# A change to a kernel

A Trainium2 kernel in raw Bass for eight cores. Each change is traced through the code before it is run; then its result is given, and at the end why.

## The inputs

From the reference program:

~~~python
kernel_name = 'mk_adaln_d1_jaxref_r8_4d2b70'
~~~

The reference program's inputs, by name, type and shape, before any split over the cores:

~~~text
L0_attn_x: float32 [8, 512, 128]
L0_attn_Wqkv: float32 [384, 128]
L0_attn_Wg: float32 [16, 128]
L0_attn_bg: float32 [16]
L0_attn_Wb: float32 [16, 128]
L0_attn_bb: float32 [16]
L0_attn_Wout: float32 [128, 128]
L0_ffn_norm1_w: float32 [128]
L0_ffn_norm2_w: float32 [128]
L0_ffn_wq: float32 [128, 128]
L0_ffn_wk: float32 [128, 128]
L0_ffn_wv: float32 [128, 128]
L0_ffn_wo: float32 [128, 128]
L0_ffn_router_w: float32 [128, 8]
L0_ffn_sh_gate: float32 [128, 256]
L0_ffn_sh_up: float32 [128, 256]
L0_ffn_sh_down: float32 [256, 128]
L0_ffn_e_gate: float32 [8, 128, 256]
L0_ffn_e_up: float32 [8, 128, 256]
L0_ffn_e_down: float32 [8, 256, 128]
L0_c: float32 [8, 128]
L0_wmod: float32 [128, 768]
~~~

## The kernel

This version passes the check below. Parts that the changes do not touch are left out, as marked.

~~~python
from contextlib import ExitStack
import concourse.bass as bass
from concourse import mybir
F32 = mybir.dt.float32
BF16 = mybir.dt.bfloat16
F32R = mybir.dt.float32r
ALU = mybir.AluOpType
ACT = mybir.ActivationFunctionType
AX = mybir.AxisListType.X
AXY = mybir.AxisListType.XY
P = 128
def adaln_block(nc, x, c, wmod, w_in, w_out, biases, w_attn, w_rout, norms, w_experts, out):
    T, D = x.shape
    H = (w_in.shape[1] - 3 * D) // 2
    DH = D // H
# ... lines 16 to 18 left out
    NF = FF // P
    NE = E + 1
    LN_EPS, RMS_EPS, L2_EPS = 1e-5, 1e-6, 1e-12
    SCALE = float(DH) ** -0.5
    assert D == P and NT * P == T
    NSEG = P // H
    L = T // NSEG
    C = DH
    N = L // C
    R = 2 * DH
    HALF = N // 2
    WARM_START = 14
# ... lines 31 to 40 stand in the diff
    KPART = (0, 1, 2, 0, 1, 0)
    ROWS = DH * len(QPART)
    MROWS = 3
    NP = H // 2
    HT, TPH = T // 2, NT // 2
    NU = 2 * TPH
    PLACED = 3
    GP = 3
    GC = DH + 1
    NM = NE * NF
    LAG = 8
    NGU = 4
# ... lines 53 to 57 left out
    with top:
        def sem(name):
            return top.enter_context(nc.semaphore(name))
        def sb(name, shape, dt=F32, stack=top):
            return stack.enter_context(nc.sbuf_tensor(name, shape, dt))
        psum = top.enter_context(nc.psum_tensor("psum", [P, 8, 512], F32))
        def bank(i):
            return psum[:, i, :]
        x_tok = sb("x_tok", [P, NT, D])
        rows = sb("rows", [P, 4, D])
        ident = sb("ident", [P, P])
# ... lines 69 to 102 left out
        s_gates = sem("modulation_guarded")
        s_cols = sem("modulation_columns")
        s_stats = sem("ln_statistics")
        s_var = sem("ln_variances")
        s_rstd = sem("roots")
        s_xn = sem("x_normalised")
        s_xnT = sem("x_transposed")
        s_hT = sem("h_modulated")
        s_proj = sem("projected")
        s_qkv_act = sem("projection_out_act")
        s_qkv_dve = sem("projection_out_dve")
        s_lanes = sem("lanes_transposed")
# ... lines 115 to 126 stand in the diff
        s_qss = sem("q_squares_summed")
        s_kk = sem("key_products")
        s_kks = sem("key_products_summed")
        s_lm = sem("late_columns_scaled")
# ... lines 131 to 136 stand in the diff
        s_rhs = sem("pool_right_hand_sides")
        s_wz = sem("chunk_rows_solved")
        s_tb = sem("transfer_products")
        s_vz = sem("value_right_hand_sides")
        s_tbs = sem("transfers_summed")
        s_tbo = sem("transfers_out")
        s_qg = sem("q_decayed")
        s_pp = sem("output_factor_products")
        s_pps = sem("output_factors_summed")
        s_py = sem("output_factors_out")
        s_state = sem("states")
        s_op = sem("output_products")
# ... lines 149 to 163 left out
        s_vch = sem("vector_chain")
# ... lines 165 to 167 left out
        with ExitStack() as gdn:
            def gb(name, shape, dt=F32):
                return sb(name, shape, dt, gdn)
            c_col = gb("c_col", [P, 1])
            c_silu = gb("c_silu", [P, 1])
            c_wide = gb("c_wide", [P, P])
            wmod_sb = gb("wmod_sb", [P, 6 * D])
            bias_sb = gb("bias_sb", [P, 2])
            scale_shift = gb("scale_shift", [P, 2])
            gb_sign = gb("gb_sign", [P, 1])
            xn = gb("xn", [P, NT, D])
            hT = gb("hT", [P, T])
            PPS = sum(N * (C - j) * R for j in range(C))
            early = gb("projections_then_products", [P, PPS])
            qkv = early[0:L, 0:3 * NSEG * D].rearrange("p (s g d) -> p s g d", s=3, g=NSEG)
            gates = early[0:L, 3 * NSEG * D:3 * NSEG * D + 2 * NSEG * H].rearrange("p (s g h) -> p s g h", s=2, g=NSEG)
            pp, at = [], 0
            for j in range(C):
                size = N * (C - j) * R
                pp.append(early[:, at:at + size].rearrange("p (n i r) -> p n i r", n=N, r=R))
                at += size
            sq = gb("sq", [P, 2, DH, L])
# ... lines 190 to 201 stand in the diff
            kd = gb("kd", [P, N, C, DH])
            qg = gb("qg", [P, N, C, DH])
            gdiag = gb("gdiag", [P, N, DH, R])
            amp = gb("amp", [P, DH, N, C, C])
            oprod = amp[:, :, :, :, :].rearrange("p d n i j -> p (d n i j)")[:, 0:NO * C * R * DH].rearrange("p (b k i r) -> p b k i r", b=NO, i=C, r=R)
            tb = gb("tb", [P, 2, C, HALF, DH, R])
            TB = C * HALF * R * DH
            tb0 = tb[:, 0].rearrange("p i n k r -> p (i n k r)")
            o16 = tb0[:, 0:L * R].rearrange("p (t r) -> p t r", r=R)
            tok16 = tb0[0:L, L * R:L * R + 2 * NSEG * D].rearrange("p (i s h d) -> p i s h d", i=2, s=NSEG, h=H)
            rT = tb0[:, L * R + 2 * NSEG * D:L * R + 2 * NSEG * D + T]
            tb1 = tb[:, 1].rearrange("p i n k r -> p (i n k r)")
            SS, SD = (NSEG - 1) * DH * DH, (NSEG - 1) * D
            bpick = tb1[:, 0:SS].rearrange("p (s j k) -> p s j k", j=DH, k=DH)
            mseg = tb1[:, SS:2 * SS].rearrange("p (s j k) -> p s j k", j=DH, k=DH)
            sx = tb1[:, 2 * SS:2 * SS + SD].rearrange("p (s h k) -> p s h k", h=H, k=DH)
            sbd = tb1[:, 2 * SS + SD:2 * SS + 2 * SD].rearrange("p (s c) -> p s c", c=D)
            assert L * R + 2 * NSEG * D + T <= TB and 2 * SS + 2 * SD <= TB
            py = gb("py", [P, N, C, R])
# ... lines 221 to 232 stand in the diff
            rep = gb("rep", [P, NSEG, H, DH])
            head_mask = gb("head_mask", [P, H])
            row_mask = gb("row_mask", [P, DH])
            cprod = gb("cprod", [P, NSEG - 1, DH, DH + 1])
            start = gb("start", [P, NSEG, DH])
        ffn = top.enter_context(ExitStack())
        def fb(name, shape, dt=F32):
            return sb(name, shape, dt, ffn)
        qs = fb("qs", [P, NP, T], BF16)
        ks = fb("ks", [P, NP, T], BF16)
        w_hi = fb("w_hi", [P, NE, 2 * FF], F32R)
        w_lo = fb("w_lo", [P, NE, 2 * FF], F32R)
# ... lines 245 to 260 left out
        after = ex[:, :, :, :].rearrange("p b k t -> p (b k t)")
# ... lines 262 to 446 left out
        def _(sp):
# ... lines 448 to 454 left out
            sp.dma_start(norm_w[:, :], norms).then_inc(s_wf, 16)
# ... lines 456 to 458 left out
            def store(i, first, n, part, broadcast, ready, value):
                sp.wait_ge(ready, value)
                src = parts[PLACED * 2 * DH:P, i, part:part + 1, :] if broadcast else parts[PLACED * 2 * DH:P, i, part:part + n, :]
                if broadcast and n > 1:
                    src = src.broadcast_to([P - PLACED * 2 * DH, n, T])
# ... lines 464 to 498 left out
        def _(pool):
            done = [0]
            def link(ins):
                done[0] += 1
                ins.then_inc(s_pch, 1)
                pool.wait_ge(s_pch, done[0])
            link(pool.memset(ident[:, :], 0.0))
            link(pool.affine_select(out=ident[:, :], in_=ident[:, :], compare_op=ALU.not_equal, fill=1.0, base=0,
                                    pattern=[[-1, P]], channel_multiplier=1))
            pool.sem_inc(s_ident, 1)
# ... lines 509 to 517 left out
                link(pool.tensor_tensor(above[:, 0:n], src, eps_wide[:, small, 0:n], ALU.add))
                pool.tensor_tensor(dst, above[:, 0:n], minus_half[:, 0:n], ALU.pow).then_inc(s_to, 1)
            root(s_var, NT, mv[:, :, 1], 0, rstd[:, :], s_rstd)
            link(pool.memset(head_mask[:, :], 1.0))
            link(pool.affine_select(out=head_mask[:, :], in_=head_mask[:, :], compare_op=ALU.is_ge, fill=0.0, base=0,
                                    pattern=[[-DH, H]], channel_multiplier=1))
            link(pool.affine_select(out=head_mask[:, :], in_=head_mask[:, :], compare_op=ALU.is_ge, fill=0.0, base=DH - 1,
                                    pattern=[[DH, H]], channel_multiplier=-1))
            link(pool.memset(gdiag[:, :, :, :], 0.0))
            link(pool.memset(sprod[:, 1:N, DH:R, :, DH:DH + 1], 0.0))
            link(pool.tensor_copy(rep[:, :, :, :], ident[:, :].rearrange("p (s h) -> p s h", s=NSEG).unsqueeze(3).broadcast_to([P, NSEG, H, DH])))
            pool.sem_inc(s_mask, 1)
            pool.wait_ge(s_gates, 1)
# ... lines 531 to 556 stand in the diff
                                   am[:, :, j:C, j:j + 1].broadcast_to([P, N, C - j, R]), ALU.mult).then_inc(s_pp, 1)
            link(pool.memset(place[:, :, :, :, :], 0.0))
            heads = ident[:, 0:PLACED * 2 * DH].rearrange("p (j g d) -> p j g d", g=2, d=DH)
            for i, plan in enumerate((QPART, KPART)):
                for r, part in enumerate(plan):
                    dst = place[:, i, part].rearrange("p j (g c) -> p j g c", g=2)[:, :, :, r:ROWS:len(QPART)]
                    pool.tensor_copy(dst, heads).then_inc(s_place, 1)
            for n in range(1, N):
                pool.wait_ge(s_py, 1 + n // HALF)
                pool.wait_ge(s_state, n)
                if n > NO:
                    pool.wait_ge(s_ops_step, n - NO)
                pool.tensor_tensor(oprod[:, n % NO], py[:, n, :, DH:R].rearrange("p i k -> p k i").unsqueeze(3).broadcast_to([P, DH, C, R]),
                                   sh[:, n].rearrange("p r k -> p k r").unsqueeze(2).broadcast_to([P, DH, C, R]), ALU.mult).then_inc(s_op, 1)
# ... lines 571 to 578 left out
            pool.sem_inc(s_rows_set, 1)
# ... lines 580 to 607 left out
            for kind, a, b in order:
# ... lines 609 to 617 left out
                elif kind == "block_residual":
                    mine = slice(a * TPH, (a + 1) * TPH)
                    pool.wait_ge(s_x3, (a + 1) * TPH)
                    link(pool.tensor_tensor(t512[:, mine, :], x3[:, mine, :], rows[:, 3, :].unsqueeze(1).broadcast_to([P, TPH, D]), ALU.mult))
# ... lines 622 to 625 left out
        def _(act):
# ... lines 627 to 633 left out
            act.activation(hT[:, :], bank(2), ACT.Identity, scale=scale_shift[:, 1:2], bias=scale_shift[:, 0:1]).then_inc(s_hT, 1)
            act.wait_ge(s_mod, 2)
            act.activation(rows[:, :, :].rearrange("p j d -> p (j d)"), bank(0), ACT.Copy).then_inc(s_rows, 1)
            act.activation(pause[:, :], scale_shift[:, 0:1], ACT.Sigmoid)
            act.wait_ge(s_gproj, 1)
            act.activation(gates[:, :, :, :].rearrange("p s g h -> p g s h"),
                           psum[0:L, NSEG - 1, 0:NSEG * 2 * H].rearrange("p (g s h) -> p g s h", g=NSEG, s=2), ACT.Copy).then_inc(s_graw, 1)
            act.wait_ge(s_glanes, 1)
            for i in range(2):
                act.activation(gl[:, i, :], bank(6)[:, i * L:(i + 1) * L], ACT.Sigmoid, bias=bias_sb[:, i:i + 1]).then_inc(s_gates_out, 1)
            for g in (0, 2):
                act.wait_ge(s_proj, g + 1)
# ... lines 646 to 666 stand in the diff
                at = f * HALF
                if f == 0:
                    act.activation(sh[:, 1], src[:, 0].rearrange("p k r -> p r k"), ACT.Copy).then_inc(s_tbo, 1)
                lo = 1 - f
                act.activation(sprod[:, at + lo:at + HALF, 0:DH, :, DH], src[:, lo:, :, 0:DH].rearrange("p n k r -> p n r k"), ACT.Copy).then_inc(s_tbo, 1)
                act.wait_ge(s_pps, f + 1)
                act.activation(py[:, at:at + HALF].rearrange("p n i r -> p (n i r)"), bank(2 + f), ACT.Copy).then_inc(s_py, 1)
            act.wait_ge(s_ops_step, HALF - 1)
            act.activation(o16[:, 0:L // 2, :].rearrange("p t r -> p (t r)"), bank(4), ACT.Copy).then_inc(s_o16, 1)
            act.wait_ge(s_ends, 1)
            act.activation(mseg[:, :, :, :].rearrange("p s j k -> p s (j k)"),
                           psum[:, 6:8, :].rearrange("p b (s c) -> p (b s) c", c=P)[:, 0:NSEG - 1, DH * DH:P], ACT.Copy).then_inc(s_mseg, 1)
            act.wait_ge(s_ops_step, N - 1)
            act.activation(o16[:, L // 2:L, :].rearrange("p t r -> p (t r)"), bank(5), ACT.Copy).then_inc(s_o16, 1)
            def by_token_out(turn, g):
                act.wait_ge(s_t1, turn + 1)
                dst = tok16[:, g // 2, :, :, 4 * (g % 2):4 * (g % 2) + 4].rearrange("t s h r -> t r (s h)")
                act.activation(dst, psum[0:L, g, :].rearrange("t (r c) -> t r c", r=4), ACT.Copy).then_inc(s_tok, 1)
# ... lines 685 to 687 left out
            act.activation(rT[:, :], bank(6), ACT.Copy).then_inc(s_rT, 1)
            act.wait_ge(s_sxT, 1)
            act.activation(sbd[:, 0:4].rearrange("p s c -> p (s c)"), bank(4), ACT.Copy).then_inc(s_sbd_act, 1)
            act.wait_ge(s_op_all, 1)
            act.activation(oT[:, :], bank(7), ACT.Copy).then_inc(s_oT, 1)
            for i in range(2):
                act.wait_ge(s_stats2, 2 * i + 2)
                act.activation(x_tok[:, 2 * i:2 * i + 2, :].rearrange("p t d -> p (t d)"), bank(4 + i)[:, 0:2 * D], ACT.Copy).then_inc(s_x1, 1)
            act.wait_ge(s_wf, 16 * NWF)
            act.activation(norm_w[:, :], norm_w[:, :], ACT.Copy, scale=float(D) ** 0.5).then_inc(s_normw, 1)
            act.wait_ge(s_normw, 1)
            for tt in range(NT):
                act.wait_ge(s_xf, tt + 1)
                act.activation(t512[:, tt, :], xf[:, tt, :], ACT.Square, accum_out=sums[:, tt:tt + 1]).then_inc(s_rms, 1)
            act.activation(pause[:, :], eps_wide[:, 0, 0:1], ACT.Exp)
            act.wait_ge(s_xrT, 2)
            act.activation(hTf[:, 0:T // 2], bank(6)[:, 0:T // 2], ACT.Copy, scale=norm_w[:, 0:1]).then_inc(s_hTf, 1)
            for i in range(2):
                act.wait_ge(s_qk, i + 1)
                act.activation(parts[:, i, 0, :], bank(3 + i), ACT.Copy).then_inc(s_p1, 1)
            for i in range(2):
                act.wait_ge(s_rest, i + 1)
                act.activation(parts[:, i, 1, :], rest[:, i, :], ACT.Copy).then_inc(s_p2, 1)
            def placed_q(p):
                u = ("place_q", p, 0)
                act.wait_ge(s_ring, place_of[u] + 1)
                act.activation(qs[:, p, :], ring_bank(u), ACT.Copy).then_inc(s_rel_act, 1)
# ... lines 715 to 719 left out
            def maxima_out(w):
# ... lines 721 to 724 left out
                act.activation(mrows[:, w % 2, :], ring_bank(u)[:, 0:HT], ACT.Copy).then_inc(s_rel_act, 1)
# ... lines 726 to 730 left out
            def weighted(g):
# ... lines 732 to 736 left out
                act.activation(ct[:, g % 2, :], bank(7)[:, 0:HT], ACT.Copy).then_inc(s_ct, 1)
            def weights_high(e):
                act.wait_ge(s_we[e % 2], 16 * (e // 2 + 1))
                act.activation(w_hi[:, e, :], w_raw[:, e % 2, :], ACT.Copy).then_inc(s_whi, 1)
            def context_rows_out(h):
                u = ("context_rows", h, 0)
                act.wait_ge(s_ring, place_of[u] + 1)
                act.activation(ctxT[:, half_of(h)], ring_bank(u)[:, 0:HT], ACT.Copy).then_inc(s_rel_act, 1)
            def squares(h):
                for tt in tiles(h):
                    act.wait_ge(s_x3, tt + 1)
                    act.activation(t512[:, tt, :], x3[:, tt, :], ACT.Square, accum_out=sums[:, tt:tt + 1]).then_inc(s_rms2, 1)
            def h2_rows_out(h):
                u = ("h2_rows", h, 0)
                act.wait_ge(s_ring, place_of[u] + 1)
                act.activation(h2T[:, half_of(h)], ring_bank(u)[:, 0:HT], ACT.Copy, scale=norm_w[:, 1:2]).then_inc(s_rel_act, 1)
                act.wait_ge(*released(u))
                act.activation(h2_hi[:, half_of(h)], h2T[:, half_of(h)], ACT.Copy).then_inc(s_h2hi, 1)
# ... lines 755 to 757 left out
            for kind, a, b in order:
# ... lines 759 to 784 left out
                elif kind == "down_out":
                    act.wait_ge(s_dn, (a + 1) * NM)
                    src = ring_bank(second_down) if a else bank(7)
                    act.activation(dT[:, half_of(a)], src[:, 0:HT], ACT.Copy, scale=gb_col[:, 0:1]).then_inc(s_dT, 1)
        @block.vector
        def _(dve):
            count = [0]
            def link(ins):
                count[0] += 1
                ins.then_inc(s_vch, 1)
                dve.wait_ge(s_vch, count[0])
            link(dve.memset(dm[:, :, :, :], 0.0))
            link(dve.memset(dm[:, :, :, :].rearrange("p n i j -> p n (i j)")[:, :, 0:C * C:C + 1], 1.0))
            dve.wait_ge(s_ident, 1)
            link(dve.tensor_copy(ident_bf[:, :], ident[:, :]))
            link(dve.tensor_reduce(row_mask[:, :], ident[:, :].rearrange("p (h v) -> p v h", v=DH), AX, ALU.add))
            link(dve.tensor_reduce(ones_rows[:, :], ident[:, :].rearrange("p (g c) -> p g c", g=2)[:, :, ROWS:ROWS + MROWS], AXY, ALU.add))
            quarters = [ident[:, 2 * f * 32:2 * (f + 1) * 32].rearrange("p (g c) -> p g c", g=2)[:, :, 0:GP * GC].rearrange("p g (j c) -> p j g c", j=GP) for f in range(2)]
# ... lines 803 to 810 left out
            dve.tensor_copy(c_wide[:, :], c_silu[:, 0:1].broadcast_to([P, P])).then_inc(s_wide, 1)
# ... lines 812 to 818 left out
            dve.sem_inc(s_cols, 1)
            link(dve.tensor_copy(gb_col[:, :], bank(1)[:, 2:3]))
            dve.sem_inc(s_cols, 1)
            dve.wait_ge(s_rows, 1)
            for g, sign in ((rows[:, 0, :], tmp[:, 0:D]), (rows[:, 3, :], tmp[:, 0:D]), (gb_col[:, :], gb_sign[:, :])):
                link(dve.tensor_scalar(sign, g, 0.0, 2.0, ALU.is_ge, ALU.mult))
                link(dve.scalar_tensor_tensor(g, g, -1.0, g, ALU.mult, ALU.max))
                link(dve.tensor_scalar(g, g, 0.25, None, ALU.max))
                link(dve.scalar_tensor_tensor(g, sign, -1.0, g, ALU.add, ALU.mult))
            link(dve.tensor_scalar(rows[:, 2, :], rows[:, 2, :], 1.0, None, ALU.add))
            dve.sem_inc(s_gates, 1)
            dve.wait_ge(s_gates_out, 2)
            a, bt = (gl[:, i, :].rearrange("p (n i) -> p n i", i=C) for i in range(2))
            flat = dm[:, :, :, :].rearrange("p n i j -> p n (i j)")
# ... lines 833 to 872 stand in the diff
            dve.wait_ge(s_rhs, 2)
            dve.wait_ge(s_kks, 1)
            for j in range(KK_NEAR):
                scaled(j)
            dve.sem_inc(s_wz, 1)
            dve.wait_ge(s_kdp, 1)
            for j in range(C):
                for f in range(2):
                    half = slice(f * HALF, (f + 1) * HALF)
                    dve.tensor_tensor(tb[:, f, j], wz[:, half, j, :].unsqueeze(2).broadcast_to([P, HALF, DH, R]),
                                      kd_psum[:, half, j, :].unsqueeze(3).broadcast_to([P, HALF, DH, R]), ALU.mult).then_inc(s_tb, 1)
                if j < C - 1:
                    m = C - 1 - j
                    t4 = solve_tmp[:, 0:N * m * R].rearrange("p (n i r) -> p n i r", n=N, r=R)
                    link(dve.tensor_tensor(t4, wz[:, :, j:j + 1, :].broadcast_to([P, N, m, R]),
                                           column(lm_psum, j).unsqueeze(3).broadcast_to([P, N, m, R]), ALU.mult))
                    link(dve.tensor_tensor(wz[:, :, j + 1:C, :], wz[:, :, j + 1:C, :], t4, ALU.subtract))
                    dve.sem_inc(s_wz, 1)
                if j == 0:
                    dve.wait_ge(s_kks, 2)
# ... lines 893 to 898 stand in the diff
            for n in range(1, N):
                if n in (1, HALF):
                    dve.wait_ge(s_tbo, 2 if n == 1 else 3)
                link(dve.tensor_tensor(sprod[:, n, :, :, 0:DH], sh[:, n].unsqueeze(2).broadcast_to([P, R, DH, DH]),
                                       transfer[n // HALF][:, n % HALF, :, DH:R].unsqueeze(1).broadcast_to([P, R, DH, DH]), ALU.mult))
                link(dve.tensor_reduce(sh[:, n + 1], sprod[:, n], AX, ALU.add))
                dve.sem_inc(s_state, 1)
            dve.wait_ge(s_rep, 1)
            ends = psum[:, 6:8, :].rearrange("p b (s v k) -> p (b s) v k", v=R, k=DH)
            link(dve.tensor_tensor(bpick[:, :, :, :], ends[:, 0:NSEG - 1, 0:DH, :].rearrange("p s v k -> p s k v"),
                                   row_mask[:, :].unsqueeze(1).unsqueeze(1).broadcast_to([P, NSEG - 1, DH, DH]), ALU.mult))
            dve.sem_inc(s_ends, 1)
# ... lines 911 to 913 left out
            for s in range(1, NSEG - 1):
                link(dve.tensor_tensor(cprod[:, s, :, 0:DH], start[:, s:s + 1, :].broadcast_to([P, DH, DH]),
                                       mseg[:, s].rearrange("p j k -> p k j"), ALU.mult))
                link(dve.tensor_reduce(start[:, s + 1, :], cprod[:, s], AX, ALU.add))
            link(dve.tensor_tensor(sx[:, :, :, :], start[:, 1:NSEG, :].unsqueeze(2).broadcast_to([P, NSEG - 1, H, DH]),
                                   head_mask[:, :].unsqueeze(1).unsqueeze(3).broadcast_to([P, NSEG - 1, H, DH]), ALU.mult))
            dve.sem_inc(s_sx, 1)
            dve.wait_ge(s_sxT, 2)
            dve.tensor_copy(sbd[:, 4:NSEG - 1].rearrange("p s c -> p (s c)"), bank(5)[:, 0:(NSEG - 5) * P]).then_inc(s_sbd_dve, 1)
            def row_of(j):
                return rows[:, j, :].unsqueeze(1).broadcast_to([P, NT, D])
# ... lines 925 to 970 left out
            def context(g):
# ... lines 972 to 976 left out
                link(dve.reciprocal(rc[:, :, 0:n], got[:, :, :, DH]))
                mine = ctx[:, h * TPH:(h + 1) * TPH, 2 * first * DH:(2 * first + n) * DH]
                link(dve.tensor_tensor(mine.rearrange("p t (h d) -> p t h d", d=DH),
                                       got[:, :, :, 0:DH], rc[:, :, 0:n].unsqueeze(3).broadcast_to([P, TPH, n, DH]), ALU.mult))
                dve.sem_inc(s_rel_dve, 1)
                dve.sem_inc(s_ctx, 1)
            def residual(h):
# ... lines 984 to 989 left out
                dve.sem_inc(s_rel_dve, 1)
# ... lines 991 to 997 left out
            def wide(i):
                return r1[:, i, :].unsqueeze(2).broadcast_to([P, TPH, E])
# ... lines 1000 to 1002 left out
            def best_logit(h):
# ... lines 1004 to 1008 left out
                dve.sem_inc(s_rel_dve, 1)
# ... lines 1010 to 1012 left out
            def second_logit():
                link(dve.scalar_tensor_tensor(rt[:, 3], rt[:, 2], -3e38, less, ALU.mult, ALU.add))
                link(dve.tensor_reduce(second, rt[:, 3], AX, ALU.max))
                dve.sem_inc(s_lgm, 1)
            def find_second():
                link(dve.tensor_tensor(rt[:, 4], rt[:, 3], second.unsqueeze(2).broadcast_to([P, TPH, E]), ALU.is_equal))
# ... lines 1019 to 1023 left out
            def exponents(h):
                dve.wait_ge(s_lge, h + 1)
                link(dve.tensor_scalar(th[:, 1], th[:, 0], -1.0, 1.0, ALU.mult, ALU.add))
                link(dve.reciprocal(th[:, 1], th[:, 1]))
                link(dve.scalar_tensor_tensor(th[:, 2], th[:, 0], 1.0, th[:, 1], ALU.add, ALU.mult))
            def difference():
                link(dve.tensor_reduce(r1[:, 2, :], th[:, 2, 0:TPH * E].rearrange("p (t e) -> p t e", e=E), AX, ALU.add))
                link(dve.reciprocal(r1[:, 2, :], r1[:, 2, :]))
                link(dve.scalar_tensor_tensor(r1[:, 4, :], th[:, 2, TPH * E:], 1.0, r1[:, 2, :], ALU.subtract, ALU.mult))
                dve.sem_inc(s_dd, 1)
            def combine(h):
# ... lines 1035 to 1037 left out
                dve.sem_inc(s_cm, 1)
            def combine_out(h):
# ... lines 1040 to 1044 left out
                dve.sem_inc(s_rel_dve, 1)
                dve.sem_inc(s_cmT, 1)
# ... lines 1047 to 1102 left out
        def _(pe):
            def keep_warm(n, dst, rhs):
                for _ in range(n):
                    pe.matmul(dst, ident[:, :], rhs, start=True, stop=True)
            pe.wait_ge(s_ident, 1)
            keep_warm(WARM_START, bank(3)[:, 0:P], ident[:, :])
            for tt in range(NT):
                pe.wait_ge(s_xn, tt + 1)
                last = pe.transpose(bank(2)[:, tt * P:(tt + 1) * P], xn[:, tt, :], ident[:, :])
# ... lines 1112 to 1114 left out
            for i, j in enumerate((0, 1, 5)):
                last = pe.matmul(bank(1)[:, i:i + 1], wmod_sb[:, j * D:(j + 1) * D], c_silu[:, 0:1], start=(i == 0), stop=True, skip_group_check=True)
# ... lines 1117 to 1119 left out
            keep_warm(WARM_H, bank(3)[:, 0:P], ident[:, :])
            pe.wait_ge(s_w, 16 * NWA)
            pe.wait_ge(s_hT, 1)
            for s in range(NSEG):
                last = pe.matmul(psum[0:L, NSEG - 1, s * 2 * H:(s + 1) * 2 * H], hT[:, s * L:(s + 1) * L], w_in_sb[:, 3 * D:3 * D + 2 * H],
                                 start=(s == 0), stop=True, skip_group_check=True)
            last.then_inc(s_gproj, 1)
            for s in range(NSEG):
                if s == 2:
                    pe.wait_ge(s_graw, 1)
                    for i in range(2):
                        last = pe.transpose(bank(6)[:, i * L:(i + 1) * L], gates[:, i].rearrange("p s h -> p (s h)"), ident[0:L, 0:L])
# ... lines 1132 to 1138 left out
                last = pe.matmul(psum[0:L, s, 0:3 * D], hT[:, s * L:(s + 1) * L], w_in_sb[:, 0:3 * D], start=True, stop=True)
                if s % 2:
                    last.then_inc(s_proj, 1)
            pe.wait_ge(s_qkv_act, 2)
            pe.wait_ge(s_qkv_dve, 2)
            def lanes_of(b, comp):
                for d in range(DH):
                    src = qkv[:, comp].rearrange("p s (h d) -> p d (s h)", d=DH)[:, d, :]
                    last = pe.transpose(bank(b)[:, d * L:(d + 1) * L], src, ident[0:L, 0:L])
                last.then_inc(s_lanes, 1)
            lanes_of(0, 1)
            lanes_of(1, 0)
# ... lines 1151 to 1180 stand in the diff
                        last.then_inc(s_tbs, 1)
            def output_factor(f, j):
                half = slice(f * HALF, (f + 1) * HALF)
                dst = bank(2 + f).rearrange("p (n i r) -> p n i r", n=HALF, r=R)
# ... lines 1185 to 1190 stand in the diff
                    pe.matmul(dst[:, :, :, DH:R], ident[:, :], qg[:, half], start=False, stop=True, skip_group_check=True).then_inc(s_pps, 1)
            factors = iter(range(C))
            for i in range(C):
                transfer_term(i)
                for _ in range(FACTORS_AFTER[i]):
                    output_factor(0, next(factors))
            for j in range(C):
                output_factor(1, j)
            def own_outputs(f):
# ... lines 1200 to 1206 stand in the diff
                    pe.matmul(dst[:, 0:C, DH:R], ident[:, :], own[:, 0:C, DH:R], start=False, stop=False, skip_group_check=True)
            def outputs(n):
                f, at = n // HALF, n % HALF * C
                dst = bank(4 + f).rearrange("p (t r) -> p t r", r=R)[:, at:at + C, :]
                pe.wait_ge(s_op, n)
                for k in range(DH):
                    last = pe.matmul(dst, ident[:, :], oprod[:, n % NO, k], start=False, stop=(k == DH - 1), skip_group_check=True)
                last.then_inc(s_ops_step, 1)
            for n in range(1, N - 1):
                if n in (1, HALF):
                    own_outputs(n // HALF)
                outputs(n)
            pe.wait_ge(s_mask, 1)
            pe.wait_ge(s_state, N)
            for s in range(NSEG - 1):
                last = pe.matmul(bank(6 + s // 4)[:, s % 4 * P:(s % 4 + 1) * P], rep[:, s].rearrange("p h v -> p (h v)"),
                                 sh[:, N].rearrange("p r k -> p (r k)"), start=(s % 4 == 0), stop=True, skip_group_check=True)
# ... lines 1224 to 1226 left out
            for g in (2, 3, 0, 1):
                for r in range(4):
                    last = pe.transpose(psum[0:L, g, r * P:(r + 1) * P], o16[:, :, 4 * g + r], ident[:, :])
                last.then_inc(s_t1, 1)
            pe.wait_ge(s_mseg, 1)
            for i, b, done in ((1, 6, 2), (0, 7, 4)):
                pe.wait_ge(s_tok, done)
                for s in range(NSEG):
                    last = pe.matmul(bank(b)[:, s * L:(s + 1) * L], tok16[:, i, s].rearrange("p h d -> p (h d)"), ident[0:L, 0:L],
                                     is_transpose=True, start=(s == 0), stop=True, skip_group_check=True)
                last.then_inc(s_t2, 1)
            pe.wait_ge(s_sx, 1)
            for s in range(NSEG - 1):
                last = pe.transpose(bank(4 + s // 4)[:, s % 4 * P:(s % 4 + 1) * P], sx[:, s].rearrange("p h k -> p (h k)"), ident[:, :])
# ... lines 1241 to 1243 left out
            for s in range(1, NSEG):
# ... lines 1245 to 1248 left out
                last = pe.matmul(bank(7)[:, s * L:(s + 1) * L], sbd[:, s - 1, :], rT[:, s * L:(s + 1) * L], start=False, stop=True, skip_group_check=True)
# ... lines 1250 to 1252 left out
            for i in range(2):
                pe.matmul(bank(4 + i)[:, 0:2 * D], ident[:, :], x_tok[:, 2 * i:2 * i + 2, :].rearrange("p t d -> p (t d)"), start=True, stop=False, skip_group_check=True)
            def by_token(b, lhsT, rhs, n=D):
                for tt in range(NT):
                    last = pe.matmul(bank(b)[:, tt * n:(tt + 1) * n], lhsT[:, tt * P:(tt + 1) * P], rhs, start=(tt == 0), stop=True, skip_group_check=True)
                return last
            pe.wait_ge(s_oT, 1)
            for tt in range(NT):
                dst = bank(4 + tt // 2)[:, tt % 2 * D:(tt % 2 + 1) * D]
                pe.matmul(dst, oT[:, tt * P:(tt + 1) * P], w_out_sb[:, :], start=False, stop=True, skip_group_check=True).then_inc(s_ao, 1)
            pe.wait_ge(s_var2, NT)
            keep_warm(WARM_NORM, bank(2), oT[:, :])
            for tt in range(NT):
                pe.wait_ge(s_xr, tt + 1)
                pe.transpose(bank(6 + tt // 2)[:, tt % 2 * P:(tt % 2 + 1) * P], xr[:, tt, :], ident[:, :]).then_inc(s_xrT, 1)
# ... lines 1268 to 1286 left out
            def scores(w, i):
# ... lines 1288 to 1297 left out
                if w == 0 and i == TPH * 2 - 1:
                    keep_warm(WARM_SCORES, bank(7)[:, 0:HT], oT[:, 0:HT])
                tt, g = h * TPH + i // 2, i % 2
                pe.matmul(dst, qs[head(g), p, tt * P:(tt + 1) * P], ks[head(g), p, :], start=True, stop=True, tile_position=(64 * g, 0)).then_inc(s_ring, 1)
            def maxima(w):
                dst = take(("maxima", w, 0))
                pe.wait_ge(s_mpart, w + 1)
                for tt in range(TPH):
                    last = pe.matmul(dst[:, tt * P:(tt + 1) * P], mpad[:, w % 2, tt, :], ident_bf[:, :], start=(tt == 0), stop=True, skip_group_check=True)
                last.then_inc(s_ring, 1)
            def shifted(w, j):
# ... lines 1309 to 1317 left out
                for i in range(2):
                    kt = 2 * j + i
                    for g in range(2):
                        last = pe.matmul(bank(3 + 2 * (n % 2) + g)[:, half_of(i)], ks[head(g), p, kt * P:(kt + 1) * P], qs[head(g), p, half_of(h)],
                                         start=True, stop=True, tile_position=(64 * g, 0), skip_group_check=True)
# ... lines 1323 to 1336 left out
            def contexts(g):
# ... lines 1338 to 1340 left out
                for tt in range(TPH):
                    last = pe.matmul(dst[:, tt * n:(tt + 1) * n], ct[:, g % 2, tt * P:(tt + 1) * P], gather[:, :, :, :].rearrange("p j g c -> p (j g c)"),
                                     start=(tt == 0), stop=True, skip_group_check=True)
                last.then_inc(s_ring, 1)
            def transposed(u, src, h):
                dst = take(u)
                for i, tt in enumerate(tiles(h)):
                    last = pe.transpose(dst[:, i * P:(i + 1) * P], src[:, tt, :], ident[:, :])
                last.then_inc(s_ring, 1)
            def projected(u, lhsT, rhs, h, n):
                dst = take(u)
                for i, tt in enumerate(tiles(h)):
                    last = pe.matmul(dst[:, i * n:(i + 1) * n], lhsT[:, tt * P:(tt + 1) * P], rhs, start=(i == 0), stop=True, skip_group_check=True)
                last.then_inc(s_ring, 1)
            def exactly(dst, w, rhs_hi, rhs_lo, start, stop):
                e, columns = w
                pe.matmul(dst, w_hi[:, e, columns], rhs_hi, start=start, stop=False, skip_group_check=True)
                pe.matmul(dst, w_lo[:, e, columns], rhs_hi, start=False, stop=False, skip_group_check=True)
                return pe.matmul(dst, w_hi[:, e, columns], rhs_lo, start=False, stop=stop, skip_group_check=True)
# ... lines 1360 to 1375 left out
            def down(u):
# ... lines 1377 to 1385 left out
                pe.matmul(dst[:, 0:HT], w_down[:, u % NM // NF, at:at + P], hid[:, u % NH, :], start=(u % NM == 0), stop=(u % NM == NM - 1), skip_group_check=True).then_inc(s_dn, 1)
                if u == NM:
                    pe.sem_inc(s_ring, 1)
            for kind, a, b in order:
# ... lines 1390 to 1414 left out
                elif kind == "combine_rows":
                    pe.wait_ge(s_cm, a + 1)
                    pe.transpose(take(u)[0:TPH * E, 0:P], comb[:, :, :].rearrange("p t e -> p (t e)"), ident[:, :]).then_inc(s_ring, 1)
# ... lines 1418 to 1421 left out
                elif kind == "block_out":
                    pe.wait_ge(s_dT, a + 1)
                    dst = take(u)
                    for i, tt in enumerate(tiles(a)):
                        last = pe.transpose(dst[:, i * P:(i + 1) * P], dT[:, tt * P:(tt + 1) * P], ident[:, :])
# ... lines 1427 to 1432 left out
def kernel(L0_attn_x, L0_attn_Wqkv, L0_attn_Wg, L0_attn_bg, L0_attn_Wb, L0_attn_bb, L0_attn_Wout,
# ... lines 1434 to 1446 left out
    norms = arr(np.stack([arr(L0_ffn_norm1_w), arr(L0_ffn_norm2_w)], axis=1))
# ... lines 1448 to 1453 left out
    shared = {"wmod": arr(L0_wmod), "w_in": w_in, "w_out": arr(arr(L0_attn_Wout).T), "biases": biases, "w_attn": w_attn,
              "w_rout": arr(L0_ffn_router_w), "norms": norms, "w_experts": w_experts}
# ... lines 1456 to 1461 left out
~~~

## The check

Each version is built for the chip and then run in the instruction-level simulator with its race detector on. The run must end, and the outputs must be finite and agree with the reference within bounds. A version can fail by a data race, a semaphore race, a deadlock, NaN or inf, wrong values, a read of memory that it has not written, or a refusal by the build. The simulator fills memory that was never written with NaN and refuses most reads of bytes that still belong to an earlier tile.

## Change 1, to the kernel above

~~~diff
--- before.py
+++ after.py
@@ -31,10 +31,8 @@
     WARM_H = 1
     WARM_SCORES = 1
     WARM_NORM = 4
-    DIAGONALS_AT = 5
     KK_NEAR = 2
-    WARM_KK = 2
-    FACTORS_AFTER = (0, 0, 1, 1, 2, 1, 1, 2)
+    FACTORS_AFTER = (0, 0, 0, 0, 0, 1, 1, 6)
     assert sum(FACTORS_AFTER) == C
     NO = 4
     QPART = (0, 0, 0, 1, 1, 2)
@@ -115,12 +113,12 @@
         s_sq = sem("squares")
         s_qraw = sem("q_lanes_out")
         s_gates_out = sem("gates")
-        s_ss = sem("squares_summed")
-        s_norm = sem("norms")
-        s_rnorm = sem("inverse_norms")
+        s_inverse = sem("inverse_square_sums")
+        s_root = sem("inverse_norms")
+        s_kscaled = sem("key_row_factors")
+        s_qscaled = sem("query_row_factors")
         s_decay = sem("decays")
-        s_kn = sem("k_normalised")
-        s_knp = sem("k_normalised_in_psum")
+        s_kraw = sem("k_lanes_out")
         s_gproj = sem("gates_projected")
         s_graw = sem("raw_gates_out")
         s_glanes = sem("gate_lanes_transposed")
@@ -131,6 +129,7 @@
         s_kd = sem("k_decayed")
         s_kdp = sem("k_decayed_in_psum")
         s_gdiag = sem("chunk_decay_diagonal")
+        s_gdp = sem("chunk_decay_diagonal_in_psum")
         s_amp = sem("qk_products")
         s_ams = sem("qk_summed")
         s_amc = sem("qk_copied")
@@ -190,12 +189,17 @@
             ss = gb("ss", [P, 2, L])
             gl = gb("gl", [P, 2, L])
             q_raw = gb("q_raw", [P, DH, L])
-            qn = gb("qn", [P, DH, L])
-            kn = gb("kn", [P, DH, L])
+            k_raw = gb("k_raw", [P, DH, L])
+            inverse = gb("inverse", [P, 2, L])
+            roots = gb("roots", [P, 2, L])
+            bts = gb("bts", [P, L])
+            btr = gb("btr", [P, L])
+            gq = gb("gq", [P, N, C])
             dm = gb("dm", [P, N, C, C])
             bdm = gb("bdm", [P, N, C, C])
             gm = gb("gm", [P, N, C])
-            bgm = gb("bgm", [P, N, C])
+            bgs = gb("bgs", [P, N, C])
+            dmq = gb("dmq", [P, N, C, C])
             am = gb("am", [P, N, C, C])
             tmp = gb("tmp", [P, D])
             wz = gb("wz", [P, N, C, R])
@@ -221,12 +225,13 @@
             pairs_at = [N * sum(C - 1 - i for i in range(j)) for j in range(C)]
             PAIRS, NEAR = pairs_at[C - 1], pairs_at[KK_NEAR]
             kkp = tb1[:, TB - DH * PAIRS:TB].rearrange("p (d c) -> p d c", d=DH)
-            kn_psum = bank(0).rearrange("p (d n i) -> p d n i", d=DH, i=C)
+            k_psum = bank(0).rearrange("p (d n i) -> p d n i", d=DH, i=C)
+            q_sums = bank(7)[:, 0:L]
             def column(flat, j):
                 return flat[:, pairs_at[j]:pairs_at[j + 1]].rearrange("p (n i) -> p n i", n=N)
             lm_psum = bank(5)[:, 256:256 + PAIRS]
             solve_tmp = psum[:, 6:8, :].rearrange("p b c -> p (b c)")
-            kd_psum = bank(3).rearrange("p (n i k) -> p n i k", n=N, k=DH)
+            kd_psum = bank(4).rearrange("p (n i k) -> p n i k", n=N, k=DH)
             transfer = [bank(f).rearrange("p (n k r) -> p n k r", n=HALF, r=R) for f in range(2)]
             sprod = gb("sprod", [P, N, R, DH, DH + 1])
             sh = gb("sh", [P, N + 1, R, DH])
@@ -531,26 +536,29 @@
             pool.wait_ge(s_wo, 16)
             link(pool.tensor_tensor(w_out_sb[:, :], w_out_sb[:, :], rows[:, 0, :], ALU.mult))
             n3 = "p d (n i) -> p n i d"
-            q4, k4 = (t[:, :, :].rearrange("p d (n i) -> p d n i", i=C) for t in (qn, kn))
+            q4, k4 = (t[:, :, :].rearrange("p d (n i) -> p d n i", i=C) for t in (q_raw, k_raw))
+            def over_rows(t):
+                return t.rearrange("p (n i) -> p n i", i=C).unsqueeze(3)
             pool.wait_ge(s_decay, 1)
-            pool.tensor_tensor(bdm[:, :, :, :], dm[:, :, :, :], gl[:, 1, :].rearrange("p (n i) -> p n i", i=C).unsqueeze(3).broadcast_to([P, N, C, C]), ALU.mult).then_inc(s_rhs, 1)
             diagonal = gdiag[:, :, :, :].rearrange("p n k r -> p n (k r)")[:, :, DH:DH * R:R + 1]
             pool.tensor_copy(diagonal, gm[:, :, C - 1:C].broadcast_to([P, N, DH])).then_inc(s_gdiag, 1)
-            pool.wait_ge(s_kn, 1)
-            pool.tensor_tensor(wz[:, :, :, DH:R], kn[:, :, :].rearrange(n3, i=C),
-                               bgm[:, :, :].unsqueeze(3).broadcast_to([P, N, C, DH]), ALU.mult).then_inc(s_rhs, 1)
-            pool.tensor_tensor(kd[:, :, :, :], kn[:, :, :].rearrange(n3, i=C),
+            pool.wait_ge(s_kraw, 1)
+            pool.tensor_tensor(kd[:, :, :, :], k_raw[:, :, :].rearrange(n3, i=C),
                                dm[:, :, C - 1, :].unsqueeze(3).broadcast_to([P, N, C, DH]), ALU.mult).then_inc(s_kd, 1)
+            pool.wait_ge(s_kscaled, 1)
+            pool.tensor_tensor(bdm[:, :, :, :], dm[:, :, :, :], over_rows(bts[:, :]).broadcast_to([P, N, C, C]), ALU.mult).then_inc(s_rhs, 1)
+            pool.tensor_tensor(wz[:, :, :, DH:R], k_raw[:, :, :].rearrange(n3, i=C),
+                               bgs[:, :, :].unsqueeze(3).broadcast_to([P, N, C, DH]), ALU.mult).then_inc(s_rhs, 1)
             pool.wait_ge(s_qraw, 1)
-            pool.wait_ge(s_rnorm, 1)
-            link(pool.tensor_tensor(qn[:, :, :], q_raw[:, :, :], ss[:, 1, :].unsqueeze(1).broadcast_to([P, DH, L]), ALU.mult))
             for d in range(DH):
                 pool.tensor_tensor(amp[:, d], q4[:, d].unsqueeze(3).broadcast_to([P, N, C, C]),
                                    k4[:, d].unsqueeze(2).broadcast_to([P, N, C, C]), ALU.mult).then_inc(s_amp, 1)
-            pool.tensor_tensor(qg[:, :, :, :], qn[:, :, :].rearrange(n3, i=C),
-                               gm[:, :, :].unsqueeze(3).broadcast_to([P, N, C, DH]), ALU.mult).then_inc(s_qg, 1)
+            pool.wait_ge(s_qscaled, 1)
+            link(pool.tensor_tensor(dmq[:, :, :, :], dm[:, :, :, :], over_rows(roots[:, 1, :]).broadcast_to([P, N, C, C]), ALU.mult))
+            pool.tensor_tensor(qg[:, :, :, :], q_raw[:, :, :].rearrange(n3, i=C),
+                               gq[:, :, :].unsqueeze(3).broadcast_to([P, N, C, DH]), ALU.mult).then_inc(s_qg, 1)
             pool.wait_ge(s_amc, 1)
-            link(pool.tensor_tensor(am[:, :, :, :], am[:, :, :, :], dm[:, :, :, :], ALU.mult))
+            link(pool.tensor_tensor(am[:, :, :, :], am[:, :, :, :], dmq[:, :, :, :], ALU.mult))
             for j in range(C):
                 pool.wait_ge(s_wz, j + 1)
                 pool.tensor_tensor(pp[j][:, :, :, :], wz[:, :, j:j + 1, :].broadcast_to([P, N, C - j, R]),
@@ -646,21 +654,27 @@
                 act.activation(qkv[:, :, 2 * g:2 * g + 2, :].rearrange("p s g d -> p g s d"),
                                psum[0:L, 2 * g:2 * g + 2, 0:3 * D].rearrange("p g (s d) -> p g s d", s=3), ACT.Copy).then_inc(s_qkv_act, 1)
             act.activation(pause[:, :], eps_wide[:, 0, 0:1], ACT.Sqrt)
-            for i in range(2):
-                act.wait_ge(s_lanes, i + 1)
-                act.activation(sq[:, i].rearrange("p d t -> p (d t)"), bank(i), ACT.Square).then_inc(s_sq, 1)
-            act.wait_ge(s_ss, 1)
-            act.activation(ss[:, 0, :], ss[:, 0, :], ACT.Sqrt).then_inc(s_norm, 1)
+            act.wait_ge(s_lanes, 1)
+            act.activation(k_raw[:, :, :].rearrange("p d t -> p (d t)"), bank(0), ACT.Copy).then_inc(s_kraw, 1)
+            act.wait_ge(s_kraw, 1)
+            act.activation(sq[:, 0], k_raw[:, :, :], ACT.Square).then_inc(s_sq, 1)
+            act.wait_ge(s_lanes, 2)
+            act.activation(sq[:, 1].rearrange("p d t -> p (d t)"), bank(1), ACT.Square).then_inc(s_sq, 1)
             act.activation(q_raw[:, :, :].rearrange("p d t -> p (d t)"), bank(1), ACT.Copy).then_inc(s_qraw, 1)
-            act.wait_ge(s_kn, 1)
-            act.activation(bank(0), kn[:, :, :].rearrange("p d t -> p (d t)"), ACT.Copy).then_inc(s_knp, 1)
-            act.wait_ge(s_ss, 2)
-            act.activation(ss[:, 1, :], ss[:, 1, :], ACT.Sqrt).then_inc(s_norm, 1)
-            act.wait_ge(s_vz, 1)
             act.wait_ge(s_kd, 1)
             act.activation(kd_psum, kd[:, :, :, :], ACT.Copy).then_inc(s_kdp, 1)
+            act.wait_ge(s_inverse, 1)
+            act.activation(roots[:, 0, :], inverse[:, 0, :], ACT.Sqrt).then_inc(s_root, 1)
+            act.wait_ge(s_gdiag, 1)
+            act.wait_ge(s_kk, 2)
+            act.wait_ge(s_qraw, 1)
+            act.wait_ge(s_sq, 2)
+            for f in range(2):
+                act.activation(bank(f), gdiag[:, f * HALF:(f + 1) * HALF].rearrange("p n k r -> p (n k r)"), ACT.Copy).then_inc(s_gdp, 1)
+            act.wait_ge(s_inverse, 2)
+            act.activation(roots[:, 1, :], inverse[:, 1, :], ACT.Sqrt).then_inc(s_root, 1)
             act.wait_ge(s_ams, 1)
-            act.activation(am[:, :, :, :].rearrange("p n i j -> p (n i j)"), bank(4), ACT.Copy).then_inc(s_amc, 1)
+            act.activation(am[:, :, :, :].rearrange("p n i j -> p (n i j)"), bank(3), ACT.Copy).then_inc(s_amc, 1)
             for f in range(2):
                 act.wait_ge(s_tbs, f + 1)
                 src = transfer[f]
@@ -833,40 +847,40 @@
             for k in range(1, C):
                 link(dve.tensor_tensor(flat[:, :, k * C:C * C:C + 1], flat[:, :, (k - 1) * C:(C - 1) * C:C + 1], a[:, :, k:C], ALU.mult))
             link(dve.tensor_tensor(gm[:, :, :], dm[:, :, :, 0], a[:, :, 0:1].broadcast_to([P, N, C]), ALU.mult))
-            link(dve.scalar_tensor_tensor(bgm[:, :, :], gm[:, :, :], -1.0, bt, ALU.mult, ALU.mult))
             dve.sem_inc(s_decay, 1)
             for g in (1, 3):
                 dve.wait_ge(s_proj, g + 1)
                 dve.tensor_copy(qkv[:, :, 2 * g:2 * g + 2, :].rearrange("p s g d -> p g s d"),
                                 psum[0:L, 2 * g:2 * g + 2, 0:3 * D].rearrange("p g (s d) -> p g s d", s=3)).then_inc(s_qkv_dve, 1)
+            k4 = k_raw[:, :, :].rearrange("p d (n i) -> p d n i", i=C)
+            def key_products(j):
+                link(dve.tensor_tensor(kkp[:, :, pairs_at[j]:pairs_at[j + 1]].rearrange("p d (n i) -> p d n i", n=N),
+                                       k4[:, :, :, j + 1:C], k_psum[:, :, :, j:j + 1].broadcast_to([P, DH, N, C - 1 - j]), ALU.mult))
+            def by_chunk(t):
+                return t.rearrange("p (n i) -> p n i", i=C)
+            dve.wait_ge(s_kraw, 1)
+            for j in range(KK_NEAR):
+                key_products(j)
+            dve.sem_inc(s_kk, 1)
             dve.wait_ge(s_sq, 1)
             link(dve.tensor_reduce(ss[:, 0, :], sq[:, 0].rearrange("p d t -> p t d"), AX, ALU.add))
             link(dve.tensor_scalar(ss[:, 0, :], ss[:, 0, :], L2_EPS * L2_EPS, None, ALU.max))
-            dve.sem_inc(s_ss, 1)
+            link(dve.reciprocal(inverse[:, 0, :], ss[:, 0, :]))
+            dve.sem_inc(s_inverse, 1)
+            link(dve.tensor_tensor(by_chunk(bts[:, :]), bt, by_chunk(inverse[:, 0, :]), ALU.mult))
+            link(dve.scalar_tensor_tensor(bgs[:, :, :], gm[:, :, :], -1.0, by_chunk(bts[:, :]), ALU.mult, ALU.mult))
+            dve.sem_inc(s_kscaled, 1)
+            for j in range(KK_NEAR, C - 1):
+                key_products(j)
+            dve.sem_inc(s_kk, 1)
+            dve.wait_ge(s_root, 1)
+            link(dve.tensor_tensor(by_chunk(btr[:, :]), bt, by_chunk(roots[:, 0, :]), ALU.mult))
             dve.wait_ge(s_lanes, 3)
             link(dve.tensor_tensor(wz[:, :, :, 0:DH], bank(3).rearrange("p (d n i) -> p n i d", d=DH, i=C),
-                                   bt.unsqueeze(3).broadcast_to([P, N, C, DH]), ALU.mult))
+                                   by_chunk(btr[:, :]).unsqueeze(3).broadcast_to([P, N, C, DH]), ALU.mult))
             dve.sem_inc(s_vz, 1)
-            dve.wait_ge(s_norm, 1)
-            link(dve.reciprocal(ss[:, 0, :], ss[:, 0, :]))
-            link(dve.tensor_tensor(kn[:, :, :], bank(0).rearrange("p (d t) -> p d t", d=DH), ss[:, 0, :].unsqueeze(1).broadcast_to([P, DH, L]), ALU.mult))
-            dve.sem_inc(s_kn, 1)
             dve.wait_ge(s_qss, 1)
-            link(dve.tensor_scalar(ss[:, 1, :], bank(2)[:, 0:L], L2_EPS * L2_EPS, None, ALU.max))
-            dve.sem_inc(s_ss, 1)
-            k4 = kn[:, :, :].rearrange("p d (n i) -> p d n i", i=C)
-            for j in range(C - 1):
-                m = C - 1 - j
-                if j == 1:
-                    dve.wait_ge(s_norm, 2)
-                    link(dve.reciprocal(ss[:, 1, :], ss[:, 1, :]))
-                    dve.sem_inc(s_rnorm, 1)
-                    dve.wait_ge(s_knp, 1)
-                one = (kn_psum if j else k4)[:, :, :, j:j + 1]
-                link(dve.tensor_tensor(kkp[:, :, pairs_at[j]:pairs_at[j + 1]].rearrange("p d (n i) -> p d n i", n=N),
-                                       k4[:, :, :, j + 1:C], one.broadcast_to([P, DH, N, m]), ALU.mult))
-                if j in (KK_NEAR - 1, C - 2):
-                    dve.sem_inc(s_kk, 1)
+            link(dve.tensor_scalar(ss[:, 1, :], q_sums, L2_EPS * L2_EPS, None, ALU.max))
             def scaled(j):
                 summed = bank(5) if j < KK_NEAR else bank(2)
                 link(dve.tensor_tensor(column(lm_psum, j), column(summed, j), bdm[:, :, j + 1:C, j], ALU.mult))
@@ -893,6 +907,12 @@
                     for late in range(KK_NEAR, C - 1):
                         scaled(late)
                     dve.sem_inc(s_lm, 1)
+                    link(dve.reciprocal(inverse[:, 1, :], ss[:, 1, :]))
+                    dve.sem_inc(s_inverse, 1)
+                if j == 1:
+                    dve.wait_ge(s_root, 2)
+                    link(dve.tensor_tensor(gq[:, :, :], gm[:, :, :], by_chunk(roots[:, 1, :]), ALU.mult))
+                    dve.sem_inc(s_qscaled, 1)
             dve.wait_ge(s_tbo, 1)
             dve.wait_ge(s_mask, 1)
             dve.sem_inc(s_state, 1)
@@ -1151,30 +1171,22 @@
             lanes_of(3, 2)
             pe.wait_ge(s_sq, 2)
             for d in range(DH):
-                last = pe.matmul(bank(2)[:, 0:L], ident[:, :], sq[:, 1, d, :], start=(d == 0), stop=(d == DH - 1))
+                last = pe.matmul(q_sums, ident[:, :], sq[:, 1, d, :], start=(d == 0), stop=(d == DH - 1))
             last.then_inc(s_qss, 1)
-            keep_warm(WARM_KK, bank(7), hT[:, :])
             for g, (dst, columns) in enumerate(((bank(5), slice(0, NEAR)), (bank(2), slice(NEAR, PAIRS)))):
                 pe.wait_ge(s_kk, g + 1)
-                if g:
-                    pe.wait_ge(s_ss, 2)
                 for d in range(DH):
                     last = pe.matmul(dst[:, columns], ident[:, :], kkp[:, d, columns], start=(d == 0), stop=(d == DH - 1))
                 last.then_inc(s_kks, 1)
-            def decay_diagonals():
-                pe.wait_ge(s_gdiag, 1)
-                pe.wait_ge(s_kk, 2)
-                pe.wait_ge(s_qraw, 1)
-                for f in range(2):
-                    pe.matmul(bank(f), ident[:, :], gdiag[:, f * HALF:(f + 1) * HALF].rearrange("p n k r -> p (n k r)"), start=True, stop=False, skip_group_check=True)
+            pe.wait_ge(s_vz, 1)
             for d in range(DH):
-                if d == DIAGONALS_AT:
-                    decay_diagonals()
                 pe.wait_ge(s_amp, d + 1)
-                last = pe.matmul(bank(4), ident[:, :], amp[:, d].rearrange("p n i j -> p (n i j)"), start=(d == 0), stop=(d == DH - 1), skip_group_check=True)
+                last = pe.matmul(bank(3), ident[:, :], amp[:, d].rearrange("p n i j -> p (n i j)"), start=(d == 0), stop=(d == DH - 1), skip_group_check=True)
             last.then_inc(s_ams, 1)
             def transfer_term(i):
                 for f in range(2):
+                    if i == 0:
+                        pe.wait_ge(s_gdp, f + 1)
                     pe.wait_ge(s_tb, 2 * i + f + 1)
                     last = pe.matmul(bank(f), ident[:, :], tb[:, f, i].rearrange("p n k r -> p (n k r)"), start=False, stop=(i == C - 1), skip_group_check=True)
                     if i == C - 1:
@@ -1185,6 +1197,7 @@
                 pe.wait_ge(s_pp, j + 1)
                 if j == 0:
                     pe.wait_ge(s_lm, 1)
+                    pe.wait_ge(s_amc, 1)
                 pe.matmul(dst[:, :, j:C, :], ident[:, :], pp[j][:, half], start=(j == 0), stop=False, skip_group_check=True)
                 if j == C - 1:
                     pe.wait_ge(s_qg, 1)
@@ -1200,7 +1213,7 @@
                 own = py[:, f * HALF:(f + 1) * HALF].rearrange("p n i r -> p (n i) r")
                 pe.wait_ge(s_py, f + 1)
                 if f == 0:
-                    pe.wait_ge(s_amc, 1)
+                    pe.wait_ge(s_tb, 2 * C)
                 dst = bank(4 + f).rearrange("p (t r) -> p t r", r=R)
                 pe.matmul(dst[:, :, 0:DH], ident[:, :], own[:, :, 0:DH], start=True, stop=False, skip_group_check=True)
                 if f == 0:
~~~

### Trace

1. The diff, in order.
- Constants: `DIAGONALS_AT` and `WARM_KK` go; `FACTORS_AFTER` becomes (0,0,0,0,0,1,1,6).
- Semaphores: ss/norm/rnorm/kn/knp go; inverse, root, kscaled, qscaled, kraw and gdp come in.
- Buffers: `qn`, `kn`, `bgm` go; `k_raw`, `inverse`, `roots`, `bts`, `btr`, `gq`, `bgs`, `dmq` come in.
- PSUM: `k_psum` bank 0, `q_sums` bank 7, `kd_psum` bank 3 to 4.
- Pool: kd, wz, amp and qg use raw k and q; bdm and dmq multiply `dm` by the new factors.
- ScalarE: copies k, takes roots of reciprocals, copies `gdiag` to banks 0 and 1, reads am from bank 3.
- VectorE: key products on raw k; new scale factors; q factors inside the solve.
- TensorE: q sums to bank 7, amp sums to bank 3, the two `start=True` diagonal matmuls gone, new waits.

2. Sizes. `D == P` = 128. A whole bank is viewed as DH×L and as DH×N×C, and also as HALF×DH×R. With C = DH, R = 2·DH, HALF = N/2, the last gives N·DH² = 512. DH = 8 gives N = 8, H = 16, NSEG = 8, L = 64, HALF = 4, R = 16, T = 512. `FACTORS_AFTER` sums to 8 = C. The new buffers are a few KiB per partition and partly replace old ones; the total cannot be formed.

3. Is the algebra preserved? With r = 1/|k| and w' = r·w, the row equation becomes w'_i = bt·r·v − Σ bt·r²·D·(k_i·k_j)·w'_j. `btr` = bt·r scales v, `bts` = bt·r² scales `bdm`, and `bgs` = −gm·bts scales raw k. Transfer and output use k_j·w'_j, so `kd` and `amp` may use raw k. The query root enters through `dmq` over row i and through `gq`. The algebra closes.

4. Are the new names written before they are read? `k_raw` is written by ScalarE with `s_kraw`, awaited by VectorE, Pool and ScalarE itself. `inverse[0]` precedes `s_inverse` 1; `roots[0]` precedes `s_root` 1; `bts` and `bgs` precede `s_kscaled`; `roots[1]` and `gq` precede `s_qscaled`, since `s_root` 2 is awaited at j = 1. `dmq` is linked on Pool before `am` uses it. Closed.

5. Bank 0 and 1 accesses. ScalarE copies bank 0 after lanes 1, then VectorE's products read it after `s_kraw`. ScalarE overwrites banks 0 and 1 after `act.wait_ge(s_kk, 2)`, `s_qraw` 1 and `s_sq` 2, so all readers have finished. TensorE's first transfer waits `s_gdp` f+1. No collision.

6. Other banks. Bank 3 holds value lanes; VectorE reads them before `s_vz`, which TensorE awaits before amp. ScalarE reads the sums after `s_ams`, and `pe.wait_ge(s_amc, 1)` precedes the output factors that reuse bank 3. Bank 4 gets kd by ScalarE; VectorE reads it in 16 products, and `pe.wait_ge(s_tb, 2 * C)` = 16 precedes `own_outputs(0)`. Bank 7's sums are read after `s_qss`, before `solve_tmp` enters banks 6 and 7. Bank 2 takes late key sums; `s_lm` guards its reuse. Each new VectorE product has at most one PSUM tensor input, as the Trainium skill's PSUM page requires. Closed.

7. Is there a cycle? ScalarE waits kd (Pool after `s_decay` and `s_kraw`), then inverse 1, which VectorE gives before waiting root 1. The `s_kk` 2 increment also comes before that root wait. VectorE's solve waits rhs 2, kks 1, kdp; at j = 0 kks 2; it then gives inverse 2 and waits root 2 at j = 1. ScalarE reaches that root after gdp, whose waits are already met. Pool amp needs only `s_qraw`; TensorE's amp loop needs `s_vz`. Nothing waits backwards.

8. Does the transfer sum still contain the diagonal? Before, `pe.matmul(bank(f), ident, gdiag..., start=True, stop=False)` wrote the data and set the bits for all 512 columns. Now ScalarE writes the data and `transfer_term(0)` runs `start=False`. The Trainium skill's PSUM page states that VectorE and ScalarE writes neither set nor clear `has_written`: a matmul without the first flag adds only where the bit is set, and overwrites where it is clear. So the bits come from TensorE's last writes into banks 0 and 1.

9. Those writes are `lanes_of(0, 1)` and `lanes_of(1, 0)`: eight calls `pe.transpose(bank(b)[:, d * L:(d + 1) * L], src, ident[0:L, 0:L])`, without a start argument. Does each raise the first flag? The kernel writes the other form where it later accumulates: `is_transpose=True, start=(s == 0)` into bank 7, followed by `sbd` matmuls with `start=False`. That spelling serves only if a plain transpose starts its own group. By the same page a first-flag matmul clears the whole 2 KiB bank over the quadrants it writes.

10. By hand for bank 0: d = 0 sets columns 0–63; d = 1 clears the bank and sets 64–127; d = 4 leaves only 256–319; d = 7 leaves only 448–511. All 128 partitions are written. Later TensorE writes go to banks 7, 5, 2 and 3, so bank 0 keeps this state; bank 1 likewise. Is the clear really bank-wide in the checked machine? `own_outputs(0)` starts only columns 0:DH of each row, then uses `start=False` on DH:R. In the passing version bank 4 had every bit set by amp sums, so stale sums would be added without a bank-wide clear. That passing result supports it.

11. Consequence at i = 0: `transfer_term(0)` overwrites columns 0–447 with `tb[:, f, 0]` and adds only in 448–511. In the (n k r) layout a chunk takes 128 columns, so chunks n = 0, 1, 2 and k = 0..3 of n = 3 in each half lose gm on the diagonal. Later terms i = 1..7 accumulate normally. All values stay finite and written; `skip_group_check=True` raises no complaint.

12. Size of the effect. The lost term carries the previous state through a chunk; `transfer[...][..., DH:R]` feeds `sh` for n = 1..7 and the segment matrices. It is a product of eight sigmoid gates, so a small gate would shrink the error; the gate biases are left out.

13. Weighing: races, bank conflicts and cycles closed in steps 5 to 7. The fault met on every schedule is the diagonal seeded by ScalarE and overwritten by the first accumulating matmul. The remaining doubts are the transpose's default flag and the size of the decay against the bound. The forecast is finite but wrong values.

Verdict before the run: it gives wrong values (chance of passing: 17 in 100).

### Result

The version passed the check.

## Why change 1 passed

A near version failed with a data race:

~~~text
PsumBankConflict: PSUM bank conflict (core 0): DVE READ(psum) and the earlier Activation READ(psum) both use PSUM bank 0, partitions 0-31, and nothing orders them: the earlier instruction is Activation instruction #14 and engine DVE is only synchronized with Activation instructions through #13.
Prior Instruction I-567 : ACT Activation out=[dt.float32@sq_set:[[1024, 128], [1, 512]]] in=[dt.float32@psum_set:[[4096, 128], [1, 512]], 0, 1, 0] func=ActivationFunctionType.Square  update:S[squares]++1
[cut]
~~~

From that version to this one:

~~~diff
--- before.py
+++ after.py
@@ -657,5 +657,6 @@
             act.wait_ge(s_lanes, 1)
             act.activation(k_raw[:, :, :].rearrange("p d t -> p (d t)"), bank(0), ACT.Copy).then_inc(s_kraw, 1)
-            act.activation(sq[:, 0].rearrange("p d t -> p (d t)"), bank(0), ACT.Square).then_inc(s_sq, 1)
+            act.wait_ge(s_kraw, 1)
+            act.activation(sq[:, 0], k_raw[:, :, :], ACT.Square).then_inc(s_sq, 1)
             act.wait_ge(s_lanes, 2)
             act.activation(sq[:, 1].rearrange("p d t -> p (d t)"), bank(1), ACT.Square).then_inc(s_sq, 1)
@@ -667,4 +668,6 @@
             act.wait_ge(s_gdiag, 1)
             act.wait_ge(s_kk, 2)
+            act.wait_ge(s_qraw, 1)
+            act.wait_ge(s_sq, 2)
             for f in range(2):
                 act.activation(bank(f), gdiag[:, f * HALF:(f + 1) * HALF].rearrange("p n k r -> p (n k r)"), ACT.Copy).then_inc(s_gdp, 1)
~~~

The easiest break is bank 0, which ScalarE and VectorE both read. ScalarE copies it to `k_raw` and increments `s_kraw`. VectorE waits on that and reads `k_psum`, a view of bank 0, in `key_products`. In the near version ScalarE then issued a Square that also read `bank(0)`. The message names that Square as Activation #14, with VectorE synchronized only through #13. The VectorE reader is likely the first key product. Two reads suffice: the Trainium skill's PSUM page says any two engines on one bank and quadrant at the same time collide, reads included, so the near version could also fail on a chip.

Here the Square reads `k_raw` in SBUF, after `act.wait_ge(s_kraw, 1)`. The Copy is then ScalarE's last read of bank 0 before VectorE starts, and the wait also orders the Square behind the Copy that writes its input.

The second risk is the diagonal that ScalarE puts in banks 0 and 1 before `start=False` matmuls. The pass allows two readings: the written-bits were set on those columns, or the lost gm term stayed within the bound. No run separates them, and the pass does not settle the chip.

The trace in hindsight. Step 9 is the first link that the printed code does not prove. It deduced the flag of `pe.transpose(bank(b)[:, d * L:(d + 1) * L], src, ident[0:L, 0:L])` from the different spelling used for bank 7, and step 10 built the bit map on that. The call prints no start argument. Step 12 then left the size open. Step 13 named both doubts, yet called the overwrite a fault met on every schedule and forecast wrong values, with 17 in 100 for a pass; the run refuted that forecast. Printed code gave a scale: `gm` at C - 1 is a product of eight sigmoid outputs, about 1/256 if each gate is near one half. That gate value is an assumption, since the biases are not printed, but it made a pass plausible even if the term is dropped.

Step 5 ended "No collision" without visiting the Square that follows the `k_raw` copy. Its operand `k_raw[:, :, :]` decides whether bank 0 has two readers at once. Step 7's "Pool amp needs only `s_qraw`" leaves out that Pool reaches the amp products only after `pool.wait_ge(s_kscaled, 1)`; VectorE gives that count before it waits on `s_root`, so the finding of no cycle stands. The counts in steps 2, 6, 10 and 11 hold; whether the passing version has the fault of steps 8 to 11 is not settled.

To carry over. When a PSUM bank gains a reader on a second engine, list every read of it that the first engine issues after the increment the second waits on. When a lost term is the forecast, estimate its size against the check before forecasting a failure.
